# A change to a kernel

A Trainium2 kernel in raw Bass. Each change is traced through the code before it is run; then its result is given, and at the end why.

## The inputs

From the reference program:

~~~python
kernel_name = 'mk_decoder_postln_d1_seqx_r4_c0ace6'
~~~

The reference program's inputs, by name, type and shape:

~~~text
x: float32 [4, 512, 256]
ctx_512: float32 [4, 1024, 128]
L0_attn_Wq: float32 [256, 1024]
L0_attn_Wk: float32 [256, 1024]
L0_attn_Wv: float32 [256, 1024]
L0_attn_Wo: float32 [1024, 256]
L0_attn_bo: float32 [256]
L0_xattn_Wk: float32 [256, 256]
L0_xattn_bk: float32 [256]
L0_xattn_Wq: float32 [256, 256]
L0_xattn_bq: float32 [256]
L0_xattn_Wv: float32 [256, 256]
L0_xattn_bv: float32 [256]
L0_xattn_Wck: float32 [128, 256]
L0_xattn_bck: float32 [256]
L0_xattn_Wcq: float32 [256, 256]
L0_xattn_bcq: float32 [256]
L0_xattn_Wcv: float32 [128, 256]
L0_xattn_bcv: float32 [256]
L0_xattn_Wp: float32 [256, 256]
L0_xattn_bp: float32 [256]
L0_ffn_w1: float32 [1024, 256]
L0_ffn_conv_w: float32 [1024, 1, 3]
L0_ffn_conv_b: float32 [1024]
L0_ffn_w2: float32 [256, 1024]
~~~

## The kernel

This version passes the check below. Parts that the changes do not touch are left out, as marked.

~~~python
from contextlib import ExitStack
import concourse.bass as bass
from concourse import mybir
ALU = mybir.AluOpType
ACT = mybir.ActivationFunctionType
AX = mybir.AxisListType
F32 = mybir.dt.float32
F32R = mybir.dt.float32r
BF16 = mybir.dt.bfloat16
F16 = mybir.dt.float16
P = 128
B, S, D = 4, 512, 256
CTX, CD = 1024, 128
H = 16
TT = S // P
KT = D // P
BANK = 512
HID = 1024
HC = HID // P
KL, QH, QL, KH = range(4)
GRP = 4
ROUND = 12582912.0
EPS = 1e-5
NEG = -1.0e30
MAX_ROW = 96
class Signal:
    def __init__(self, sem, per_batch, ahead=0):
        self.sem, self.per_batch, self.ahead = sem, per_batch, ahead
    def wait(self, eng, b, n):
        eng.wait_ge(self.sem, b * self.per_batch + (self.ahead + n))
class Attention:
    def __init__(self, name, dh, keys, causal, lag, ring, by_vector, sem):
        self.name, self.dh, self.keys, self.causal = name, dh, keys, causal
        self.lag, self.ring = lag, ring
        self.scale = dh ** -0.5
        self.wide = dh == 64
        self.kt = keys // P
        self.rows = 2 * dh if self.wide else MAX_ROW
        self.vcols = 3 * dh + 1
        self.ocols = dh + 1 if self.wide else 3 * dh + 1
        if causal:
            self.units = [[(0, 0)], [(1, 0), (3, 384)], [(2, 0)]]
            self.widths = [512, 512, 256]
            self.row_units = [[(3, 0, 0), (2, 1, 0), (0, 1, 384)], [(1, 2, 0)]]
            self.row_at = {0: 0, 1: 1}
            self.max_at = 0
            self.neg_at = 0
            self.out_at = 2
        else:
            self.units = [[(j, 0)] for j in range(self.kt)]
            self.widths = [512] * self.kt
            self.row_units = [[(i, 2 * (i % 2), 0)] for i in range(TT)]
            self.row_at = {0: 0, 2: 1, 4: 2, 6: 3}
            self.max_at = 5
            self.neg_at = 5
            self.out_at = 4
        self.U, self.R = len(self.units), len(self.row_units)
        self.by_vector = by_vector
        self.nv = len(by_vector)
        self.np = self.U - self.nv
        self.loads = 4 if self.wide else 2
        U, R = self.U, self.R
        self.loaded = [Signal(sem(f"{name}_loaded{s}"), 4 * 16 * self.loads) for s in range(GRP)]
        self.max_rows = [Signal(sem(f"{name}_max_rows{s}"), 4 * 32) for s in range(GRP)]
        self.row_ready = Signal(sem(f"{name}_row_ready"), H * R)
        self.row_read = Signal(sem(f"{name}_row_read"), H * R, 2)
        self.maxed = Signal(sem(f"{name}_maxed"), H)
        self.max_turned = Signal(sem(f"{name}_max_turned"), H)
        self.negated = Signal(sem(f"{name}_negated"), H)
        self.scored = Signal(sem(f"{name}_scored"), H * U)
        self.exped = Signal(sem(f"{name}_exped"), H * U, 2)
        self.split_v = Signal(sem(f"{name}_split_v"), H * self.nv)
        self.split_p = Signal(sem(f"{name}_split_p"), H * self.np)
        self.summed = Signal(sem(f"{name}_summed"), H * U, ring)
        self.stored = Signal(sem(f"{name}_stored"), H, 2)
    def blocks(self, u):
        out = []
        for j, c in self.units[u]:
            for qt in range(j if self.causal else 0, TT):
                out.append((j, qt, c + (qt - (j if self.causal else 0)) * P))
        return out
def owners(units, who):
    count, out = {}, []
    for n in range(units):
        w = who(n)
        count[w] = count.get(w, 0) + 1
        out.append((w, count[w]))
    return out
def decoder_layer(nc, a, out):
    ctx = ExitStack()
    with ctx:
        def sb(name, shape, dt, scope=ctx):
            return scope.enter_context(nc.sbuf_tensor(name, shape, dt))
        def sem(name):
            return ctx.enter_context(nc.semaphore(name))
        def sig(name, per_batch, ahead=0):
            return Signal(sem(name), per_batch, ahead)
        ident = sb("ident", [P, P], F32)
        identb = sb("identb", [P, P], BF16)
        ones = sb("ones", [P, P], F32)
# ... lines 101 to 112 left out
        xt = sb("xt", [P, KT, S], F32)
        cs = sb("cs", [P, CTX // P, CD], F32)
        ct = sb("ct", [P, CTX], F32)
        x1 = sb("x1", [P, TT, D], F32)
        x2 = sb("x2", [P, TT, D], F32)
# ... lines 118 to 120 left out
        rstd = sb("rstd", [P, TT], F32)
        mx = sb("mx", [P, GRP, TT], F32)
        nm = sb("nm", [TT, GRP, 2, P], F32R)
        rec = sb("rec", [P, 2, TT], F32)
# ... lines 125 to 177 left out
        v16 = sb("v16", [P, H, TT, 49], BF16, vroom)
        vc16 = sb("vc16", [P, H, CTX // P, 49], BF16, vroom)
        vroom.close()
        v_held = sb("v_held", [P, H * TT * 193], BF16)
        del v_held
        sroom = ExitStack()
        wq, wk, wv = (sb(n, [P, KT, H * 64], F32, sroom) for n in ("wq", "wk", "wv"))
        sroom.close()
        sroom = ExitStack()
        qk1, qk2 = (sb(n, [P, GRP, 2, S], F32R, sroom) for n in ("qk1", "qk2"))
        sroom.close()
        sroom = ExitStack()
        qkd = sb("qkd", [P, GRP, S + CTX], F32R, sroom)
        sroom.close()
        s_held = sb("s_held", [P, 8 * 1024], F32)
        del s_held
        vs64 = sb("vs64", [P, GRP, TT, 193], BF16)
        vs64_room = vs64
        yroom = ExitStack()
        r1 = sb("r1", [P, 2, BANK], F32, yroom)
        yroom.close()
        yroom = ExitStack()
        vs16 = sb("vs16", [P, GRP, CTX // P, 49], BF16, yroom)
        yroom.close()
        y1 = sb("y1", [P, TT, H * 64], F32)
        ps = ctx.enter_context(nc.psum_tensor("ps", [P, 4, BANK], F32))
        ps_s = ctx.enter_context(nc.psum_tensor("ps_s", [P, 2, BANK], F32))
        ps_o = ctx.enter_context(nc.psum_tensor("ps_o", [P, 2, BANK], F32))
        near_stack = nc.dram_tensor("near_stack", (H, 48, 2 * S), F32).ap()
        cross_stack = nc.dram_tensor("cross_stack", (H, 48, S + CTX), F32).ap()
        wide = Attention("wide", 64, S, True, 2, 4, (0,), sem)
        near = Attention("near", 16, S, True, 2, 4, (0,), sem)
        cross = Attention("cross", 16, CTX, False, 4, 8, (1, 4, 7), sem)
        wide.v_src, near.v_src, cross.v_src = v64, v16, vc16
        i_loads, i_consts, i_sums, i_total = sem("i_loads"), sem("i_consts"), sem("i_sums"), sem("i_total")
        i_wq, i_turned, i_kept = sem("i_wq"), sem("i_turned"), sem("i_kept")
        x_in, c_in, w_in, wx_in = sig("x_in", 16), sig("c_in", 16), sig("w_in", 48), sig("wx_in", 7 * 16)
        y_out = sig("y_out", 16, 16)
        N1 = 26
        own1 = owners(N1, lambda n: "act" if n < 2 else "dve")
        p1, p1_act, p1_dve = sig("p1", N1), sig("p1_act", 2), sig("p1_dve", 24)
        v_a, v_b, v_c = sig("v_a", 8), sig("v_b", 8), sig("v_c", 8, 2)
        qk_hi = sig("qk_hi", 16)
        x_bo = sig("x_bo", 1, 1)
        N2 = 30
        own2 = owners(N2, lambda n: "act" if n in (0, 2, 4, 6, 10, 11, 20, 21) else "dve")
        p2, p2_act, p2_dve = sig("p2", N2), sig("p2_act", 8), sig("p2_dve", 22)
        st_hi, st_lo = sig("st_hi", 10), sig("st_lo", 10)
        st_out = [sig(f"st_out{s}", 48 * (3 if s < 2 else 2), 48) for s in range(4)]
        u_f, u_a, u_r, u_b, u_c = sig("u_f", 6), sig("u_a", 6), sig("u_r", 6), sig("u_b", 6), sig("u_c", 6, 2)
        ln_var, ln_sd = sig("ln_var", 3), sig("ln_sd", 3)
        x1_done, x1_bp = sig("x1_done", 1), sig("x1_bp", 1)
        N3 = 19
        own3 = owners(N3, lambda n: "act" if n in (0, 1, 4, 5, 6, 16) else "dve")
        p3, p3_act, p3_dve = sig("p3", N3), sig("p3_act", 6), sig("p3_dve", 13)
        y_sum, xq_done, diag_done = sig("y_sum", 1), sig("xq_done", 1), sig("diag_done", 2)
        mid, conved, silued, absed = sig("mid", HC), sig("conved", HC), sig("silued", HC), sig("absed", HC)
        maxed = sig("hmaxed", HC, 2)
        hq_done, out_done = sig("hq_done", 2), sig("out_done", 1)
        block = ctx.enter_context(nc.Block())
        everyone = (wide, near, cross)
        def q_rows(k, s, rows, lo, hi):
            return qk1[rows, s, 0, lo:hi] if k.wide else qkd[rows, s, lo:hi]
        def k_rows(k, s, rows, lo, hi):
            return qk1[rows, s, 1, lo:hi] if k.wide else qkd[rows, s, S + lo:S + hi]
        def vslots(k):
            return vs64 if k.wide else vs16
        def probs(k):
            return (p_cross, pl_cross) if k is cross else (p_self, pl_self)
        def ysum(k):
            return y1 if k.wide else (y2 if k is near else y3)
        def upper(t):
            return t.bitcast(BF16).rearrange("p (n two) -> p n two", two=2)[:, :, 1]
        def groups(eng, b, body):
            with eng.Fori(0, H // GRP - 1) as g:
                body(g, eng.snap(b * (H // GRP) + g), False)
            body(H // GRP - 1, eng.snap(b * (H // GRP) + (H // GRP - 1)), True)
        def v_dst(m, part):
            t = vc16 if m < 4 else v16
            at = 2 * (m if m < 4 else m - 4)
            return t[:, :, at:at + 2, 16 * part:16 * part + 16].rearrange("p h t d -> p t h d")
        def v_view(m):
            return vrest[:, m % 2, :].rearrange("p (t h d) -> p t h d", t=2, d=16)
        @block.sync
        def _(eng):
# ... lines 263 to 269 left out
            for n, name in enumerate(("L0_xattn_bq", "L0_xattn_bk", "L0_xattn_bcq", "L0_xattn_bck")):
                setup.append((cols[:, n, :], a[name].rearrange("(c p) -> p c", p=P)))
            assert len(setup) == SETUP_LOADS
            for dst, src in setup:
                eng.dma_start(dst, src, allow_slow_non_contiguous=True).then_inc(i_loads, 16)
            def load_head(k, s, g):
                done = k.loaded[s].sem
                if k.wide:
                    half, c = slice(64 * (s // 2), 64 * (s // 2) + 64), bass.ds(2 * g + s % 2, 1)
                    at = bass.ds(g * GRP + (2 * (s % 2) + s // 2), 1)
                    for to, frm in ((qk1[0:64, s], qk[half, c, QH::2, :]), (qk1[64:128, s], qk[half, c, QL:, :]),
                                    (qk2[0:64, s], qk[half, c, KL:QL, :])):
                        eng.dma_start(to.bitcast(F32).unsqueeze(1), frm.bitcast(F32)).then_inc(done, 16)
                else:
                    at = bass.ds(g * GRP + s, 1)
                    stack = near_stack if k is near else cross_stack
                    eng.dma_start(qkd[0:48, s, 0:S + k.keys].bitcast(F32),
                                  stack[at].rearrange("a r n -> (a r) n")).then_inc(done, 16)
                eng.dma_start(vslots(k)[:, s, 0:k.kt, :].unsqueeze(1), k.v_src[:, at, :, :]).then_inc(done, 16)
            def max_row(k, s):
                for part in range(2):
                    r = slice(MAX_ROW + part, MAX_ROW + part + 1)
                    to = qk2[r, s, 1, :] if k.wide else qkd[r, s, 0:S]
                    eng.dma_start(to.bitcast(F32).rearrange("o (a n) -> o a n", a=TT),
                                  nm[:, s, part, :].bitcast(F32)).then_inc(k.max_rows[s].sem, 16)
            def attend(k, b):
                for s in range(GRP):
                    load_head(k, s, 0)
                k.negated.wait(eng, b, 1)
                max_row(k, 0)
                def body(g, n, last):
                    neg = [eng.snap(n * GRP + (i + 2)) for i in range(GRP)]
                    done = [eng.snap(n * (GRP * k.U) + (k.ring + (i + 1) * k.U)) for i in range(GRP)]
                    for i in range(GRP):
                        if not last or i < GRP - 1:
                            eng.wait_ge(k.negated.sem, neg[i])
                            max_row(k, (i + 1) % GRP)
                        if not last:
                            eng.wait_ge(k.summed.sem, done[i])
                            eng.nop()
                            load_head(k, i, g + 1)
                groups(eng, b, body)
            with eng.Fori(0, B) as b:
                eng.wait_ge(cross.summed.sem, eng.snap(b * cross.summed.per_batch + cross.ring))
                for t, name in ((wv, "L0_attn_Wv"), (wq, "L0_attn_Wq"), (wk, "L0_attn_Wk")):
                    eng.dma_start(t[:], a[name].rearrange("(k p) n -> p k n", p=P)).then_inc(w_in.sem, 16)
                eng.dma_start(xs[:].unsqueeze(1), a["x"][bass.ds(b, 1)].rearrange("a (t p) d -> p a t d", p=P))\
                   .then_inc(x_in.sem, 16)
                eng.dma_start(cs[:].unsqueeze(1), a["ctx_512"][bass.ds(b, 1)].rearrange("a (t p) d -> p a t d", p=P))\
                   .then_inc(c_in.sem, 16)
                vcs = eng.snap(b * v_c.per_batch + (v_c.ahead + 8))
                lo = eng.snap(b * p1_dve.per_batch + 24)
                p1s = eng.snap(b * p1.per_batch + N1)
                eng.wait_ge(p1.sem, p1s)
                eng.nop()
                eng.wait_ge(v_c.sem, vcs)
                eng.nop()
                eng.wait_ge(p1_dve.sem, lo)
                eng.nop()
                attend(wide, b)
                sm = eng.snap(b * wide.summed.per_batch + (wide.ring + H * wide.U))
                eng.wait_ge(wide.summed.sem, sm)
                for n, name in (("wxck", "L0_xattn_Wck"), ("wxcv", "L0_xattn_Wcv")):
                    eng.dma_start(wx[n][:], a[name]).then_inc(wx_in.sem, 16)
                for n, name in (("wxq", "L0_xattn_Wq"), ("wxk", "L0_xattn_Wk"), ("wxv", "L0_xattn_Wv"),
                                ("wxcq", "L0_xattn_Wcq"), ("wxp", "L0_xattn_Wp")):
                    eng.dma_start(wx[n][:], a[name].rearrange("(k p) n -> p k n", p=P)).then_inc(wx_in.sem, 16)
                los = [eng.snap(b * st_lo.per_batch + (n + 1)) for n in range(10)]
                for n, (which, c, half) in enumerate(STAGED):
                    s = n % 4
                    eng.wait_ge(st_lo.sem, los[n])
                    stack = near_stack if which in ("q", "k") else cross_stack
                    first = half * S + (S if which in ("k", "ck") else 0)
                    lo_at = 2 if which in ("q", "cq") else 1
                    for r in range(3):
                        eng.dma_start(stack[8 * c:8 * c + 8, 16 * r:16 * r + 16, first:first + S],
                                      stage[:, s, int(r == lo_at), :].bitcast(F32)).then_inc(st_out[s].sem, 16)
                outs = [eng.snap(b * st_out[s].per_batch + st_out[s].ahead + st_out[s].per_batch) for s in range(4)]
                ucs = eng.snap(b * u_c.per_batch + (u_c.ahead + 6))
                for s in range(4):
                    eng.wait_ge(st_out[s].sem, outs[s])
# ... lines 351 to 353 left out
                attend(near, b)
                sm = eng.snap(b * near.summed.per_batch + (near.ring + H * near.U))
                eng.wait_ge(near.summed.sem, sm)
                eng.nop()
                attend(cross, b)
            eng.wait_ge(y_out.sem, y_out.ahead + B * 16)
        @block.tensor
        def _(eng):
# ... lines 362 to 364 left out
            for n in range(8):
# ... lines 366 to 368 left out
                    eng.wait_ge(i_wq, 2)
                if n >= 4:
                    eng.wait_ge(i_kept, n - 3)
                bank = ps[:, n % 4, :].bitcast(BF16)
                for j in range(4):
                    if n < 4:
                        src = w1q[:, 4 * (n % 2) + j, P * (n // 2):P * (n // 2) + P]
                    else:
                        src = w2q[:, j % 2, P * (2 * (n - 4) + j // 2):P * (2 * (n - 4) + j // 2) + P]
                    mm = eng.transpose(bank[:, j * P:(j + 1) * P], src, identb[:, :])
                mm.then_inc(i_turned, 1)
            eng.wait_ge(i_kept, 8)
            def free(b, own, n, act, dve):
                if n >= 4:
                    who, count = own[n - 4]
                    (act if who == "act" else dve).wait(eng, b, count)
            def turn(bank, src, n=4):
                for j in range(n):
                    mm = eng.transpose(bank[:, j * P:(j + 1) * P], src(j), ident[:, :])
                return mm
            def attend(k, b):
                vs = vslots(k)
                pr, pl = probs(k)
                U, R = k.U, k.R
                def row_unit(n, i, r):
                    if r == 0:
                        eng.wait_ge(k.loaded[i % GRP].sem, (n + (i // GRP + 1)) * (16 * k.loads))
                    eng.wait_ge(k.row_read.sem, n * (GRP * R) + (i * R + r - 1 + k.row_read.ahead))
                    s = i % GRP
                    for qt, bank, c in k.row_units[r]:
                        spans = [(0, P * (qt + 1))] if k.causal else [(0, BANK), (BANK, BANK)]
                        for x, (k0, w) in enumerate(spans):
                            mm = eng.matmul(ps[:, bank + x, c:c + w], q_rows(k, s, slice(0, k.rows), qt * P, (qt + 1) * P),
                                            k_rows(k, s, slice(0, k.rows), k0, k0 + w), start=True, stop=True)
                        if k.causal:
                            mm = eng.matmul(ps[:, bank, c + qt * P:c + (qt + 1) * P], identb[:, :], mask_q[:, :],
                                            start=False, stop=True, skip_group_check=True)
                    mm.then_inc(k.row_ready.sem, 1)
                def turn_max(n, i):
                    eng.wait_ge(k.maxed.sem, n * GRP + (i + 1))
                    if k.causal:
                        dst = ps[0:TT, 3, 0:P]
                    else:
                        eng.wait_ge(k.stored.sem, n * GRP + (i - 1 + k.stored.ahead))
                        dst = ps_o[0:TT, i % 2, 384:384 + P]
                    eng.transpose(dst, mx[:, i % GRP, :], ident[:, :]).then_inc(k.max_turned.sem, 1)
                def score(n, i, u):
                    if u == 0:
                        eng.wait_ge(k.max_rows[i].sem, (n + 1) * 32)
                    eng.wait_ge(k.exped.sem, n * (GRP * U) + (i * U + u - 1 + k.exped.ahead))
                    bank = (i * U + u) % 2
                    rows = slice(0, MAX_ROW + 2)
                    for j, c in k.units[u]:
                        q0 = j * P if k.causal else 0
                        w = S - q0
                        dst = ps_s[:, bank, c:c + w]
                        if k.wide:
                            eng.matmul(dst, qk1[:, i, 1, j * P:(j + 1) * P], qk1[:, i, 0, q0:S],
                                       start=True, stop=False)
                            mm = eng.matmul(dst, qk2[rows, i, 0, j * P:(j + 1) * P], qk2[rows, i, 1, q0:S],
                                            start=False, stop=True)
                        else:
                            mm = eng.matmul(dst, k_rows(k, i, rows, j * P, (j + 1) * P), q_rows(k, i, rows, q0, S),
                                            start=True, stop=True)
                        if k.causal:
                            mm = eng.matmul(ps_s[:, bank, c:c + P], identb[:, :], mask_k[:, :],
                                            start=False, stop=True, skip_group_check=True)
                    mm.then_inc(k.scored.sem, 1)
                def weigh(n, i, u):
                    s = (i * U + u) % k.ring
                    if u in k.by_vector:
                        eng.wait_ge(k.split_v.sem, n * (GRP * k.nv) + (i * k.nv + k.by_vector.index(u) + 1))
                    else:
                        at = [x for x in range(U) if x not in k.by_vector].index(u)
                        eng.wait_ge(k.split_p.sem, n * (GRP * k.np) + (i * k.np + at + 1))
                    if u == 0:
                        eng.wait_ge(k.stored.sem, n * GRP + (i - 1 + k.stored.ahead))
                    hi = upper(pr[:, s, :])
                    blocks = k.blocks(u)
                    for x, (j, qt, c) in enumerate(blocks):
                        dst = ps_o[:, i % 2, qt * k.ocols:(qt + 1) * k.ocols]
                        first = u == 0 and x == 0
                        last = u == U - 1
                        hi_t, lo_t = hi[:, c:c + P], pl[:, s, c:c + P]
                        if k.wide:
                            eng.matmul(dst, hi_t, vs[:, i, j, 0:65], start=first, stop=False, skip_group_check=True)
                            eng.matmul(dst[:, 0:64], hi_t, vs[:, i, j, 65:129], start=False, stop=False,
                                       skip_group_check=True)
                            eng.matmul(dst[:, 0:64], hi_t, vs[:, i, j, 129:193], start=False, stop=False,
                                       skip_group_check=True)
                            eng.matmul(dst, lo_t, vs[:, i, j, 0:65], start=False, stop=False, skip_group_check=True)
                            mm = eng.matmul(dst[:, 0:64], lo_t, vs[:, i, j, 65:129], start=False, stop=last,
                                            skip_group_check=True)
                        else:
                            eng.matmul(dst, hi_t, vs[:, i, j, :], start=first, stop=False, skip_group_check=True)
                            mm = eng.matmul(dst, lo_t, vs[:, i, j, :], start=False, stop=last, skip_group_check=True)
                    mm.then_inc(k.summed.sem, 1)
                n0 = eng.snap(b * (H // GRP))
                for i in range(2):
                    for r in range(R):
                        row_unit(n0, i, r)
                turn_max(n0, 0)
                def body(g, n, last):
                    for t in range(GRP * U + k.lag):
                        i, u = divmod(t, U)
                        if t < GRP * U:
                            score(n, i, u)
                            if u == k.max_at and k.causal and (not last or i < GRP - 1):
                                turn_max(n, i + 1)
                            if u in k.row_at and (not last or i < 2):
                                row_unit(n, i + 2, k.row_at[u])
                        if t >= k.lag:
                            weigh(n, (t - k.lag) // U, (t - k.lag) % U)
                        if t < GRP * U and u == k.max_at and not k.causal and (not last or i < GRP - 1):
                            turn_max(n, i + 1)
                groups(eng, b, body)
                k.row_read.wait(eng, b, H * R)
                k.negated.wait(eng, b, H)
            with eng.Fori(0, B) as b:
                for n in range(N1):
                    free(b, own1, n, p1_act, p1_dve)
                    bank = ps[:, n % 4, :]
                    if n < 2:
                        if n == 0:
                            x_in.wait(eng, b, 16)
                        mm = turn(bank, lambda t, n=n: xs[:, t, n * P:(n + 1) * P])
                    elif n < 10:
                        if n == 2:
                            p1_act.wait(eng, b, 2)
                            w_in.wait(eng, b, 48)
                        t, half = divmod(n - 2, 2)
                        for kt in range(KT):
                            mm = eng.matmul(bank, xt[:, kt, t * P:(t + 1) * P], wv[:, kt, half * 512:half * 512 + 512],
                                            start=(kt == 0), stop=(kt == KT - 1))
                    else:
                        c, which = divmod(n - 10, 2)
                        w = wk if which else wq
                        for kt in range(KT):
                            mm = eng.matmul(bank, w[:, kt, c * P:(c + 1) * P], xt[:, kt, :],
                                            start=(kt == 0), stop=(kt == KT - 1))
                    mm.then_inc(p1.sem, 1)
                p1_dve.wait(eng, b, 24)
                attend(wide, b)
                for n in range(N2):
                    free(b, own2, n, p2_act, p2_dve)
                    bank = ps[:, n % 4, :]
                    if n < 8:
                        if n == 0:
                            wide.stored.wait(eng, b, H)
                        mm = turn(bank, lambda t, n=n: y1[:, t, n * P:(n + 1) * P])
                    elif n < 10:
# ... lines 520 to 543 left out
                    elif n < 22:
                        if n == 20:
                            x1_done.wait(eng, b, 1)
                        mm = turn(bank, lambda t, n=n: x1[:, t, (n - 20) * P:(n - 19) * P])
                    elif n < 26 or n >= 28:
                        if n == 22:
                            p2_act.wait(eng, b, 8)
# ... lines 551 to 566 left out
                attend(near, b)
                near.stored.wait(eng, b, H)
                attend(cross, b)
                for n in range(N3):
                    free(b, own3, n, p3_act, p3_dve)
# ... lines 572 to 615 left out
        def _(eng):
            for k in everyone:
                eng.sem_inc(k.exped.sem, k.exped.ahead)
            eng.sem_inc(y_out.sem, y_out.ahead)
            for n in range(8):
                eng.wait_ge(i_turned, n + 1)
                src = ps[:, n % 4, :].bitcast(BF16)[:, 0:512]
                if n < 4:
                    dst = w1t[:, n // 2, 512 * (n % 2):512 * (n % 2) + 512]
                else:
                    dst = w2t[:, 2 * (n - 4):2 * (n - 4) + 2, :].rearrange("p c n -> p (c n)")
                eng.activation(dst, src, ACT.Copy).then_inc(i_kept, 1)
            def attend(k, b):
                pr, _ = probs(k)
                def body(g, n, last):
                    for i in range(GRP):
                        for u in range(k.U):
                            t = i * k.U + u
                            w = k.widths[u]
                            eng.wait_ge(k.scored.sem, n * (GRP * k.U) + (t + 1))
                            eng.wait_ge(k.summed.sem, n * (GRP * k.U) + (t + 1))
                            eng.activation(pr[:, t % k.ring, 0:w], ps_s[:, t % 2, 0:w], ACT.Exp, scale=k.scale)\
                               .then_inc(k.exped.sem, 1)
                groups(eng, b, body)
            def norm_sd(b, n):
                ln_var.wait(eng, b, n)
                eng.activation(sd[:, :], mv[:, :, 1], ACT.Sqrt, bias=eps[:, 0:1]).then_inc(ln_sd.sem, 1)
            with eng.Fori(0, B) as b:
# ... lines 644 to 646 left out
                def v_mid(v):
                    p1_dve.wait(eng, b, v + 1)
                    t, half = divmod(v, 2)
                    eng.activation(v64[:, 8 * half:8 * half + 8, t, 65:129],
                                   r1[:, v % 2, :].rearrange("p (h d) -> p h d", d=64), ACT.Copy).then_inc(v_b.sem, 1)
# ... lines 652 to 672 left out
                def stage_hi(m, n):
                    which, c, half = STAGED[m]
                    p2.wait(eng, b, n + 1)
                    st_out[m % 4].wait(eng, b, 48 * (m // 4))
                    eng.activation(stage[:, m % 4, 0, :], ps[:, n % 4, :], ACT.Identity,
                                   bias=cols[:, COLS[which], c:c + 1]).then_inc(st_hi.sem, 1)
                def v_parts(m):
                    if m < 6:
                        u_f.wait(eng, b, m + 1)
                        eng.activation(v_dst(m, 0), v_view(m), ACT.Copy).then_inc(u_a.sem, 1)
                    if m:
                        u_r.wait(eng, b, m)
                        eng.activation(v_dst(m - 1, 1), v_view(m - 1), ACT.Copy).then_inc(u_b.sem, 1)
# ... lines 686 to 699 left out
                attend(near, b)
                attend(cross, b)
                for n in (0, 1):
                    p3.wait(eng, b, n + 1)
# ... lines 704 to 711 left out
                def silu(c):
                    conved.wait(eng, b, c + 1)
                    eng.activation(ht[:, c, :], conv[:, c % 2, :], ACT.Silu).then_inc(silued.sem, 1)
                    silued.wait(eng, b, c + 1)
                    maxed.wait(eng, b, c - 1)
                    eng.activation(habs[:, c % 2, :], ht[:, c, :], ACT.Abs).then_inc(absed.sem, 1)
# ... lines 718 to 731 left out
        def _(eng):
            for k in everyone:
                eng.sem_inc(k.row_read.sem, k.row_read.ahead)
                eng.sem_inc(k.stored.sem, k.stored.ahead)
            eng.sem_inc(maxed.sem, maxed.ahead)
            eng.memset(eps[:, :], EPS)
            eng.drain()
            eng.wait_ge(i_loads, 16 * SETUP_LOADS)
            for n, w in enumerate((w1n, w2n)):
                eng.tensor_reduce(wsum[:, n:n + 1], w[:].rearrange("p c n -> p (c n)"), AX.X, ALU.add,
                                  apply_absolute_value=True).then_inc(i_sums, 1)
            eng.wait_ge(i_total, 1)
            eng.tensor_scalar(wscale[:, :], ps[:, 0, 0:2], 1.0 / (HID * D), 1e-5, ALU.mult, ALU.max)
            eng.drain()
            eng.reciprocal(winv[:, :], wscale[:, :])
            eng.drain()
            for n, (w, q) in enumerate(((w1n, w1q), (w2n, w2q))):
                eng.tensor_scalar(w[:], w[:], winv[:, n:n + 1], ROUND, ALU.mult, ALU.add)
                eng.drain()
                eng.tensor_scalar(w[:], w[:], ROUND + 1, ROUND - 1, ALU.min, ALU.max)
                eng.drain()
                eng.tensor_scalar(q[:], w[:], ROUND, None, ALU.subtract).then_inc(i_wq, 1)
            def attend(k, b):
                pr, pl = probs(k)
                U, R = k.U, k.R
                y = ysum(k)
                def row_max(n, i, r):
                    eng.wait_ge(k.row_ready.sem, n * (GRP * R) + (i * R + r + 1))
                    for qt, bank, c in k.row_units[r]:
                        w = P * (qt + 1) if k.causal else CTX
                        src = ps[:, bank:bank + 2, :].rearrange("p a n -> p (a n)") if not k.causal else ps[:, bank, :]
                        op = eng.tensor_reduce(mx[:, i % GRP, qt:qt + 1], src[:, c:c + w], AX.X, ALU.max)
                    op.then_inc(k.row_read.sem, 1)
                    if r == R - 1:
                        eng.drain().then_inc(k.maxed.sem, 1)
                def negate(n, i):
                    eng.wait_ge(k.max_turned.sem, n * GRP + (i + 1))
                    src = ps[0:TT, 3, 0:P] if k.causal else ps_o[0:TT, i % 2, 384:384 + P]
                    s = i % GRP
                    eng.tensor_scalar(nm[:, s, 0, :], src, -1.0, None, ALU.mult)
                    eng.drain()
                    eng.scalar_tensor_tensor(out=nm[:, s, 1, :], in0=src, scalar=-1.0,
                                             in1=nm[:, s, 0, :].bitcast(F32), op0=ALU.mult, op1=ALU.subtract)\
                       .then_inc(k.negated.sem, 1)
                def split(n, i, u):
                    t = i * U + u
                    w = k.widths[u]
                    eng.wait_ge(k.exped.sem, n * (GRP * U) + (t + 1 + k.exped.ahead))
                    s = t % k.ring
                    eng.tensor_tensor(pl[:, s, 0:w], pr[:, s, 0:w], upper(pr[:, s, 0:w]), ALU.subtract)\
                       .then_inc(k.split_v.sem, 1)
                def store(g, n, i):
                    eng.wait_ge(k.summed.sem, n * (GRP * U) + ((i + 1) * U + k.ring))
                    o = ps_o[:, i % 2, 0:TT * k.ocols].rearrange("p (t c) -> p t c", c=k.ocols)
                    eng.reciprocal(rec[:, i % 2, :], o[:, :, k.ocols - 1])
                    if not k.wide:
                        eng.tensor_reduce(osum[:, i % 2, :, :], o[:, :, 0:48].rearrange("p t (a d) -> p t d a", a=3),
                                          AX.X, ALU.add)
                    eng.drain()
                    src = o[:, :, 0:64] if k.wide else osum[:, i % 2, :, :]
                    h = g * GRP + (2 * (i % 2) + i // 2 if k.wide else i)
                    eng.tensor_tensor(y[:, :, bass.ds(h * k.dh, k.dh)], src,
                                      rec[:, i % 2, :].unsqueeze(2).broadcast_to([P, TT, k.dh]), ALU.mult)\
                       .then_inc(k.stored.sem, 1)
                n0 = eng.snap(b * (H // GRP))
                for i in range(2):
                    for r in range(R):
                        row_max(n0, i, r)
                negate(n0, 0)
                def body(g, n, last):
                    for i in range(GRP):
                        for u in range(U):
                            if u == k.neg_at and k.causal and (not last or i < GRP - 1):
                                negate(n, i + 1)
                            if u in k.row_at and (not last or i < 2):
                                row_max(n, i + 2, k.row_at[u])
                            if u in k.by_vector:
                                split(n, i, u)
                            if u == k.out_at and i:
                                store(g, n, i - 1)
                            if u == k.neg_at and not k.causal and (not last or i < GRP - 1):
                                negate(n, i + 1)
                    store(g, n, GRP - 1)
                groups(eng, b, body)
            def norm(b, x, nth):
                for t in range(TT):
                    eng.bn_stats(stats[:, t, :], x[:, t, :])
                eng.drain()
                for t in range(TT):
                    op = eng.bn_aggr(mv[:, t, :], stats[:, t, :])
                op.then_inc(ln_var.sem, 1)
                ln_sd.wait(eng, b, nth)
                eng.reciprocal(rstd[:, :], sd[:, :])
                eng.drain()
                for t in range(TT):
                    op = eng.tensor_scalar(x[:, t, :], x[:, t, :], mv[:, t, 0:1], rstd[:, t:t + 1],
                                           ALU.subtract, ALU.mult)
                return op
            def scales(src, n, out_scale):
                eng.tensor_scalar(mc[:, :], src, 1e-5, None, ALU.max)
                eng.drain()
                eng.reciprocal(inv[:, :], mc[:, :])
                eng.tensor_scalar(out_scale[:, :], mc[:, :], wscale[:, n:n + 1], 1.0 / 127.0, ALU.mult, ALU.mult)
                eng.drain()
                eng.tensor_scalar(inv[:, :], inv[:, :], 127.0, None, ALU.mult)
                eng.drain()
            with eng.Fori(0, B) as b:
                for v in range(8):
                    v_a.wait(eng, b, v + 1)
                    v_c.wait(eng, b, v - 1)
# ... lines 842 to 858 left out
                eng.memset(qkd[0:96].bitcast(F32), 0.0)
                eng.memset(qkd[96:128, :, S:S + CTX].bitcast(F32), 1.0)
                x_bo.wait(eng, b, 1)
                for n in (8, 9):
# ... lines 863 to 868 left out
                def stage_lo(m, n):
                    which, c, half = STAGED[m]
                    st_hi.wait(eng, b, m + 1)
                    eng.scalar_tensor_tensor(out=stage[:, m % 4, 1, :], in0=ps[:, n % 4, :],
                                             scalar=cols[:, COLS[which], c:c + 1],
                                             in1=stage[:, m % 4, 0, :].bitcast(F32), op0=ALU.add,
                                             op1=ALU.subtract).then_inc(p2_dve.sem, 1)
                    eng.drain().then_inc(st_lo.sem, 1)
                def v_rest(m, n):
                    p2.wait(eng, b, n + 1)
                    u_c.wait(eng, b, m - 1)
                    eng.tensor_tensor(vrest[:, m % 2, :].rearrange("p (t d) -> p t d", t=2),
                                      ps[:, n % 4, :].rearrange("p (t d) -> p t d", t=2),
                                      rows[:, 3 if m < 4 else 2, :].unsqueeze(1).broadcast_to([P, 2, D]), ALU.add)\
                       .then_inc(p2_dve.sem, 1)
                    eng.drain().then_inc(u_f.sem, 1)
                    u_a.wait(eng, b, m + 1)
                    eng.tensor_tensor(v_view(m), v_view(m), v_dst(m, 0), ALU.subtract).then_inc(u_r.sem, 1)
# ... lines 887 to 896 left out
                attend(near, b)
                attend(cross, b)
                eng.drain()
                eng.tensor_tensor(y2[:], y2[:], y3[:], ALU.add).then_inc(y_sum.sem, 1)
# ... lines 901 to 921 left out
                for t in range(TT):
                    op = eng.tensor_scalar(diag[:, t, :], ident[:, :], d1[:, t:t + 1], None, ALU.mult)
                op.then_inc(diag_done.sem, 1)
                def convolve(c):
                    mid.wait(eng, b, c + 1)
                    for tap, at in ((0, 0), (2, 2)):
                        op = eng.scalar_tensor_tensor(out=conv[:, c % 2, :], in0=hpad[:, c % 3, at:at + S],
                                                      scalar=convw[:, c, tap:tap + 1], in1=conv[:, c % 2, :],
                                                      op0=ALU.mult, op1=ALU.add)
                        if tap == 0:
                            eng.drain()
                    op.then_inc(conved.sem, 1)
                def largest(c):
                    absed.wait(eng, b, c + 1)
                    if c == 0:
                        eng.tensor_copy(hmax[:, :], habs[:, 0, :])
                    else:
                        eng.tensor_tensor(hmax[:, :], hmax[:, :], habs[:, c % 2, :], ALU.max)
                    eng.drain().then_inc(maxed.sem, 1)
# ... lines 941 to 957 left out
                for t in range(TT):
                    op = eng.tensor_scalar(diag[:, t, :], ident[:, :], inv[:, t:t + 1], None, ALU.mult)
                op.then_inc(diag_done.sem, 1)
                p3_act.wait(eng, b, 6)
# ... lines 962 to 981 left out
        def _(eng):
            eng.sem_inc(v_c.sem, v_c.ahead)
            eng.sem_inc(u_c.sem, u_c.ahead)
            eng.sem_inc(x_bo.sem, x_bo.ahead)
            for t in (ident, identb):
                eng.memset(t[:, :], 0.0)
            for t in (ones, mask_q, mask_k):
                eng.memset(t[:, :], 1.0 if t is ones else 0.0)
            eng.drain()
            for t in (ident, identb):
                eng.affine_select(out=t[:, :], in_=t[:, :], compare_op=ALU.not_equal, fill=1.0, base=0,
                                  pattern=[[-1, P]], channel_multiplier=1)
# ... lines 994 to 998 left out
            def attend(k, b):
                pr, pl = probs(k)
                def body(g, n, last):
                    for i in range(GRP):
                        for u in range(k.U):
                            if u in k.by_vector:
                                continue
                            t = i * k.U + u
                            w = k.widths[u]
                            s = t % k.ring
                            eng.wait_ge(k.exped.sem, n * (GRP * k.U) + (t + 1 + k.exped.ahead))
                            eng.tensor_tensor(pl[:, s, 0:w], pr[:, s, 0:w], upper(pr[:, s, 0:w]), ALU.subtract)\
                               .then_inc(k.split_p.sem, 1)
                groups(eng, b, body)
            for k in everyone:
                eng.sem_inc(k.summed.sem, k.ring)
            for s in range(4):
                eng.sem_inc(st_out[s].sem, st_out[s].ahead)
            with eng.Fori(0, B) as b:
                for v in range(8):
# ... lines 1019 to 1036 left out
                attend(near, b)
                attend(cross, b)
SETUP_LOADS = 13
CONSTS = 1
STAGED = [("ck", 0, 0), ("ck", 0, 1), ("ck", 1, 0), ("ck", 1, 1), ("q", 0, 0), ("k", 0, 0), ("q", 1, 0),
          ("k", 1, 0), ("cq", 0, 0), ("cq", 1, 0)]
COLS = {"q": 0, "k": 1, "cq": 2, "ck": 3}
_INS = ['x', 'ctx_512', 'L0_attn_Wq', 'L0_attn_Wk', 'L0_attn_Wv', 'L0_attn_Wo', 'L0_attn_bo', 'L0_xattn_Wk',
# ... lines 1045 to 1047 left out
def kernel(**inputs):
    import numpy as np
    import concourse.bacc as bacc
    from concourse.bass_utils import run_bass_kernel_spmd
    nc = bacc.Bacc("TRN2", target_bir_lowering=False, num_devices=1)
    arrays, aps = {}, {}
    for name in _INS:
        x = np.ascontiguousarray(inputs[name])
        arrays[f"in_{name}"] = x
        aps[name] = nc.dram_tensor(f"in_{name}", x.shape, mybir.dt.from_np(x.dtype), kind="ExternalInput").ap()
    out = nc.dram_tensor("out_y", (B, S, D), F32, kind="ExternalOutput").ap()
# ... lines 1059 to 1062 left out
~~~

## The check

Each version is built for the chip and then run in the instruction-level simulator with its race detector on. The run must end, and the outputs must be finite and agree with the reference within bounds. A version can fail by a data race, a semaphore race, a deadlock, NaN or inf, wrong values, a read of memory that it has not written, or a refusal by the build. The simulator fills memory that was never written with NaN and refuses most reads of bytes that still belong to an earlier tile.

## Change 1, to the kernel above

~~~diff
--- before.py
+++ after.py
@@ -207,7 +207,7 @@
         cross_stack = nc.dram_tensor("cross_stack", (H, 48, S + CTX), F32).ap()
         wide = Attention("wide", 64, S, True, 2, 4, (0,), sem)
         near = Attention("near", 16, S, True, 2, 4, (0,), sem)
-        cross = Attention("cross", 16, CTX, False, 4, 8, (1, 4, 7), sem)
+        cross = Attention("cross", 16, CTX, False, 4, 8, (3, 6), sem)
         wide.v_src, near.v_src, cross.v_src = v64, v16, vc16
         i_loads, i_consts, i_sums, i_total = sem("i_loads"), sem("i_consts"), sem("i_sums"), sem("i_total")
         i_wq, i_turned, i_kept = sem("i_wq"), sem("i_turned"), sem("i_kept")
@@ -409,8 +409,7 @@
                     if k.causal:
                         dst = ps[0:TT, 3, 0:P]
                     else:
-                        eng.wait_ge(k.stored.sem, n * GRP + (i - 1 + k.stored.ahead))
-                        dst = ps_o[0:TT, i % 2, 384:384 + P]
+                        dst = ps_o[0:TT, (i + 1) % 2, 384:384 + P]
                     eng.transpose(dst, mx[:, i % GRP, :], ident[:, :]).then_inc(k.max_turned.sem, 1)
                 def score(n, i, u):
                     if u == 0:
@@ -766,7 +765,7 @@
                         eng.drain().then_inc(k.maxed.sem, 1)
                 def negate(n, i):
                     eng.wait_ge(k.max_turned.sem, n * GRP + (i + 1))
-                    src = ps[0:TT, 3, 0:P] if k.causal else ps_o[0:TT, i % 2, 384:384 + P]
+                    src = ps[0:TT, 3, 0:P] if k.causal else ps_o[0:TT, (i + 1) % 2, 384:384 + P]
                     s = i % GRP
                     eng.tensor_scalar(nm[:, s, 0, :], src, -1.0, None, ALU.mult)
                     eng.drain()
~~~

### Trace

1. The diff, hunk by hunk.
 - Hunk 1: `cross` gets `by_vector` (3, 6) in place of (1, 4, 7). `nv` goes 3 to 2 and `np` 5 to 6. It touches `split_v`, `split_p` and who writes the `pl_cross` slots.
 - Hunk 2: in `turn_max`, the non-causal branch loses its wait on `k.stored`, and its bank goes from `i % 2` to `(i + 1) % 2`. Columns 384:512, partitions 0:4 of `ps_o`.
 - Hunk 3: `negate` reads that same new bank.

2. Hunk 1, counts. For cross U=8, the non-vector units are [0,1,2,4,5,7].
 - GpSimd increments `split_p` six times a head. `weigh` waits for `n*24 + i*6 + at + 1`; head 0, unit 4 gives at=3, value n*24+4, the fourth increment. Head 3, unit 7 gives n*24+24, the last of the group.
 - Vector: head 1, unit 6 waits for n*8 + 2 + 1 + 1 = n*8+4, the fourth increment. `Signal` takes `H * self.nv` and `H * self.np`, and the code forms waits from the same fields. The counts agree.

3. Can the new split deadlock?
 - Vector runs split(i,3) at u=3, store(i-1) at u=4, negate(i+1) at u=5, split(i,6) at u=6.
 - store(i-1) needs weigh(i-1,7), issued at t=8i+3, whose split is on GpSimd and needs only `exped`.
 - split(i,6) follows negate(i+1), which needs the transpose at t=8i+5. Its consumer weigh(i,6) comes at t=8(i+1)+2. No cycle.
 - The `pl` slot is u, since ring=8. Its rewrite waits for `exped` of t+8, and that exp waits for `summed` of t. Closed by `eng.wait_ge(k.summed.sem, n * (GRP * k.U) + (t + 1))`.

4. Hunk 2, prologue: `turn_max(n0, 0)` now writes bank 1. The last near head in bank 1 is head 15, and `near.stored.wait(eng, b, H)` precedes `attend(cross, b)`. The removed wait had value n*4+1, already met by the two ahead. The next writer of bank 1 is weigh(1,0) at t=12, behind score(1,0), which waits for `max_rows[1]`. negate(0) precedes negate(1) on Vector, and negate(1) precedes that row. Clean here.

5. Hunk 2, the first loop trip with u=5, i=0: `turn_max(n, 1)`, bank (1+1)%2 = 0.
 - Who uses bank 0 then? `weigh` writes `ps_o[:, i % 2, ...]`, and at t=5 it has just done unit t-4=1 of head 0, bank 0. Units 2 to 7 of head 0 are still to come, at t=6..11.
 - So the transpose lands in the bank of an open accumulation. The old bank was 1, that of head i-1, which the stored wait had freed.
 - Middle trip i=2: turn_max(3) goes to bank 0, and head 2 is open in bank 0. Trip i=3, not last: turn_max(4) goes to bank 1, and head 3 is in bank 1. It is so at every trip.

6. Are the bytes disjoint? Head sums use columns 0:196 (4*49), the transpose 384:512. Bytes do not overlap, but the bank and quadrant 0 are shared.

7. Hunk 3: is Vector's read ordered against Tensor's next writes?
 - negate(1) waits for `max_turned`, then `tensor_scalar` and `scalar_tensor_tensor` read bank 0, partitions 0:4.
 - Tensor goes on: score(0,6) waits only for `exped`; row_unit(2,3) waits for `row_read` n*16+11+2, so row_max(2,2), which Vector does at u=4, before negate(1). Then weigh(0,2) writes bank 0, all partitions.
 - weigh(0,2) waits for `split_p` of unit 2, made by GpSimd from `exped`, and `stored` is waited for only at u=0. weigh(0,3) waits for split_v of unit 3, which Vector does before negate(1).
 - Nothing makes weigh(0,2) wait for `negated`. The first wait that does is score(1,0) at t=8, through `max_rows`, after weigh(0,3) at t=7. The pair is unordered.
 - The Trainium skill's PSUM page says a TensorE write and a VectorE read in one bank and quadrant collide, even on disjoint columns, and raise PSUM_COLLISION.

8. A second consequence: the has_written bits. The Trainium skill's PSUM page says a first_mm write clears the bits of the whole bank over the quadrants touched. If the fp32 transpose is issued as a single start matmul, partitions 0:32 lose their bits, and weigh(0,2) with `start=False` overwrites the sums of units 0 and 1. The results would be finite but cover only keys from 256 on. The flag that `transpose` sets is not printed.

9. Other readers: store(i) reads bank i%2 after negate(i+1) on Vector and after all `summed`. The next transpose into that bank follows weigh(i+2,0), which waits for store(i). Closed.

10. Weighing: hunk 1 is sound. Hunks 2 and 3 put the max turn into the bank in use. The unordered Vector read against the Tensor write arises at the first cross head and should be reported during the run, before outputs are compared. Wrong values from cleared bits are the runner-up. The forecast is a PSUM bank conflict.

Verdict before the run: it fails with a data race (chance of passing: 4 in 100).

### Result

The version failed with a data race.

~~~text
PsumBankConflict: PSUM bank conflict (core 0): DVE READ(ps_o) and the earlier PE WRITE(ps_o) both use PSUM bank 6, partitions 0-31, and nothing orders them: the earlier instruction is PE instruction #1986 and engine DVE is only synchronized with PE instructions through #1975.
Prior Instruction I-2547 :  PE Matmult out=[dt.float32@ps_o_set+147:[[1024, 128], [1, 49]]] in=[dt.bfloat16@vs16_set+98:[[1568, 128], [1, 49]], dt.float16@pl_cross_set+1408:[[4096, 128], [1, 128]]] start_tensor_calc=False stop_tensor_calc=False tile_size=(128, 128) tile_position=(0, 0)  update:S[cross_summed]++1
Current Instruction I-5647 : DVE TensorScalarPtr wait:S[cross_max_turned]>=R[DVE_tmp_5644] out=[dt.float32r@nm_set+256:[[1024, 4], [1, 128]]] in=[dt.float32@ps_o_set+384:[[1024, 4], [1, 128]], -1] op0=AluOpType.mult reverse0=False op1=AluOpType.bypass reverse1=False apply_transpose=False is_tensor_scalar_addr=False is_scalar_tensor_tensor=False is_tensor_tensor_scan=False negate_second_output=False 
~~~

## Trying a fix

Step 7 found it. The matmul at `ps_o` +147 with `pl_cross` +1408 is `weigh(0, 2)`, qt 3; DVE's read at +384 shares bank 6 with it, synchronized only through PE #1975, not #1986. The turn must precede `weigh(i, 0)`, and that weigh must await `negated`.

~~~diff
--- before.py
+++ after.py
@@ -52,5 +52,5 @@
             self.row_units = [[(i, 2 * (i % 2), 0)] for i in range(TT)]
             self.row_at = {0: 0, 2: 1, 4: 2, 6: 3}
-            self.max_at = 5
+            self.max_at = 3
             self.neg_at = 5
             self.out_at = 4
@@ -477,4 +477,6 @@
                             if u in k.row_at and (not last or i < 2):
                                 row_unit(n, i + 2, k.row_at[u])
+                        if not k.causal and u == k.lag and (not last or i < GRP - 1):
+                            eng.wait_ge(k.negated.sem, n * GRP + (i + 2))
                         if t >= k.lag:
                             weigh(n, (t - k.lag) // U, (t - k.lag) % U)
~~~

The transpose at t=8i+3 now precedes `weigh(i, 0)` at 8i+4, which waits for `negate(i + 1)`, so no sum is open and no written bit is lost. The bank's old reader, `store(i - 2)`, precedes the last row maximum, hence `maxed`. The risk is a deadlock: `negate(i + 1)` needs `row_unit(i + 2, 2)`, `score(i, 3)` and `weigh(i - 1, 7)`, all issued before the new wait. The last head skips it. A pass is likely. Chance of passing: 88 in 100.

The patched version passed the check.

The run confirms the two edits together, without the `stored` wait; the patched version was not run on a chip. It cures the fault and keeps all three hunks. It gives up the overlap of `negate(i + 1)` with the start of head i's sums. "The turn must precede `weigh(i, 0)`" is too strong: another bank would also do, given its own ordering.

## Why change 1 failed

The Trainium skill's PSUM page decides it: a TensorE write beside a VectorE read in one bank and quadrant raises an error and can return wrong data. Before, `turn_max(i)` used head i's own bank, freed by the `stored` wait, and `weigh(i,0)` stood behind `score(i,0)`, whose `max_rows` wait follows `negate(i)`. On hardware an overlap in time could end so; this was not run there.

The trace in hindsight. The forecast was right, and step 7 decided it.

Step 7 also holds false words: "`row_read` n*16+11+2, so row_max(2,2), which Vector does at u=4". The wait is n*16 + (2*4 + 3 - 1 + 2) = n*16+12. With the two ahead it needs ten increments, the tenth being `row_max(2,1)`, done at u=2. That still precedes `negate(1)`, so the finding stands.

The result settles the missing order. It does not settle step 8, cleared has_written bits, which rested on an unprinted flag of `transpose`. In the patched version each turn inside the loop enters its bank before `weigh(i,0)` opens the sums there, so there are no partial sums in that bank for cleared bits to lose.

To carry over. When a scratch transpose moves to another PSUM bank, with or without the loss of a wait, list which accumulation is open in that bank at that trip, and check that the reader's completion gates the next matmul into the same bank and quadrant, even where columns are disjoint.
